# A change to a kernel

A Trainium2 kernel in Tile for eight cores. Each change is traced through the code before it is run; then its result is given, and at the end why.

## The reference

~~~python
import numpy as np
import jax
import jax.numpy as jnp
def _softmax(x, axis=-1):
    return jax.nn.softmax(x, axis=axis)
def _gelu(x):
    return jax.nn.gelu(x, approximate=True)
def _silu(x):
    return jax.nn.silu(x)
def _sigmoid(x):
    return jax.nn.sigmoid(x)
def _layernorm(x, axis=-1, eps=1e-05):
    m = jnp.mean(x, axis=axis, keepdims=True)
    v = jnp.var(x, axis=axis, keepdims=True)
    return (x - m) / jnp.sqrt(v + eps)
def _scatter_add(tgt, idx, src, axis=0):
    return tgt.at[idx].add(src)
def _segment_sum(src, seg, n):
    return jax.ops.segment_sum(src, seg, n)
kernel_name = 'mk_seq_preln_d1_jaxref_r8_80a1b8'
def setup_float32(seed: int=0):
    np.random.seed(seed)
    _w = jnp.asarray
    def _L0_attn_setup():
        import jax, jax.numpy as jnp
        import numpy as np
        HEAD_NUM = 16
        key = jax.random.key(0)
        ks = jax.random.split(key, 9)
        B, S, D = (4, 256, 128)
        def xavier(k, shape):
            limit = jnp.sqrt(6.0 / (shape[0] + shape[1]))
            return jax.random.uniform(k, shape, jnp.float32, -limit, limit)
        return {'x': jax.random.normal(ks[0], (B, S, D), jnp.float32), 'Wq': xavier(ks[1], (D, D)), 'bq': jnp.zeros((D,), jnp.float32), 'Wk': xavier(ks[2], (D, D)), 'bk': jnp.zeros((D,), jnp.float32), 'Wv': xavier(ks[3], (D, D)), 'bv': jnp.zeros((D,), jnp.float32), 'Wo': xavier(ks[4], (D, D)), 'bo': jnp.zeros((D,), jnp.float32)}
    _L0_attn_in = _L0_attn_setup()
    def _L0_ffn_setup():
        import jax, jax.numpy as jnp
        import numpy as np
        B, S, D, F, E = (2, 256, 128, 512, 8)
        LN_EPS = 1e-05
        def _layer_norm(x, gamma, beta):
            mu = jnp.mean(x, axis=-1, keepdims=True)
            var = jnp.mean(jnp.square(x - mu), axis=-1, keepdims=True)
            return (x - mu) * jax.lax.rsqrt(var + LN_EPS) * gamma + beta
        key = jax.random.key(0)
        ks = jax.random.split(key, 8)
        def xavier(k, shape):
            fan_in, fan_out = (shape[-1], shape[-2])
            a = jnp.sqrt(6.0 / (fan_in + fan_out))
            return jax.random.uniform(k, shape, jnp.float32, -a, a)
        return {'tgt': jax.random.normal(ks[0], (B, S, D), jnp.float32), 'Wr': xavier(ks[1], (E, D)), 'br': jnp.zeros((E,), jnp.float32), 'W1': xavier(ks[2], (E, F, D)), 'b1': jnp.zeros((E, F), jnp.float32), 'W2': xavier(ks[3], (E, D, F)), 'b2': jnp.zeros((E, D), jnp.float32), 'gamma': jnp.ones((D,), jnp.float32), 'beta': jnp.zeros((D,), jnp.float32)}
    _L0_ffn_in = _L0_ffn_setup()
    _d = {'L0_attn_x': _L0_attn_in['x'], 'L0_attn_Wq': _L0_attn_in['Wq'], 'L0_attn_bq': _L0_attn_in['bq'], 'L0_attn_Wk': _L0_attn_in['Wk'], 'L0_attn_bk': _L0_attn_in['bk'], 'L0_attn_Wv': _L0_attn_in['Wv'], 'L0_attn_bv': _L0_attn_in['bv'], 'L0_attn_Wo': _L0_attn_in['Wo'], 'L0_attn_bo': _L0_attn_in['bo'], 'L0_ffn_Wr': _L0_ffn_in['Wr'], 'L0_ffn_br': _L0_ffn_in['br'], 'L0_ffn_W1': _L0_ffn_in['W1'], 'L0_ffn_b1': _L0_ffn_in['b1'], 'L0_ffn_W2': _L0_ffn_in['W2'], 'L0_ffn_b2': _L0_ffn_in['b2'], 'L0_ffn_gamma': _L0_ffn_in['gamma'], 'L0_ffn_beta': _L0_ffn_in['beta']}
    _x0 = _d['L0_attn_x']
    _d['L0_attn_x'] = jax.random.normal(jax.random.fold_in(jax.random.key(0), 1), (8, 512, 128), dtype=_x0.dtype)
    del _x0
    return _d
def reference_float32(L0_attn_x, L0_attn_Wq, L0_attn_bq, L0_attn_Wk, L0_attn_bk, L0_attn_Wv, L0_attn_bv, L0_attn_Wo, L0_attn_bo, L0_ffn_Wr, L0_ffn_br, L0_ffn_W1, L0_ffn_b1, L0_ffn_W2, L0_ffn_b2, L0_ffn_gamma, L0_ffn_beta):
    def _L0_attn_ref(x, Wq, bq, Wk, bk, Wv, bv, Wo, bo):
        import jax, jax.numpy as jnp
        import numpy as np
        HEAD_NUM = 16
        B, S, D = x.shape
        H = HEAD_NUM
        hd = D // H
        def proj(W, b):
            return (x @ W.T + b).reshape(B, S, H, hd).transpose(0, 2, 1, 3)
        Q, K, V = (proj(Wq, bq), proj(Wk, bk), proj(Wv, bv))
        scale = 1.0 / jnp.sqrt(jnp.float32(hd))
        scores = jnp.einsum('bhqd,bhkd->bhqk', Q, K) * scale
        attn = jax.nn.softmax(scores, axis=-1)
        out = jnp.einsum('bhqk,bhkd->bhqd', attn, V)
        out = out.transpose(0, 2, 1, 3).reshape(B, S, D)
        return out @ Wo.T + bo
    def _L0_ffn_ref(tgt, Wr, br, W1, b1, W2, b2, gamma, beta):
        import jax, jax.numpy as jnp
        import numpy as np
        B, S, D, F, E = (2, 256, 128, 512, 8)
        LN_EPS = 1e-05
        def _layer_norm(x, gamma, beta):
            mu = jnp.mean(x, axis=-1, keepdims=True)
            var = jnp.mean(jnp.square(x - mu), axis=-1, keepdims=True)
            return (x - mu) * jax.lax.rsqrt(var + LN_EPS) * gamma + beta
        logits = jnp.einsum('bsd,ed->bse', tgt, Wr) + br
        top_v, top_i = jax.lax.top_k(logits, 2)
        top_w = jax.nn.softmax(top_v, axis=-1)
        n_exp = logits.shape[-1]
        router_w = jnp.sum(jax.nn.one_hot(top_i, n_exp, dtype=top_w.dtype) * top_w[..., None], axis=-2)
        h = jnp.einsum('bsd,efd->bsef', tgt, W1) + b1
        h = jax.nn.relu(h)
        o = jnp.einsum('bsef,edf->bsed', h, W2) + b2
        tgt2 = jnp.einsum('bsed,bse->bsd', o, router_w)
        return _layer_norm(tgt + tgt2, gamma, beta)
    x = L0_attn_x
    x = x + _L0_attn_ref(_layernorm(x, axis=-1), L0_attn_Wq, L0_attn_bq, L0_attn_Wk, L0_attn_bk, L0_attn_Wv, L0_attn_bv, L0_attn_Wo, L0_attn_bo)
    x = x + _L0_ffn_ref(_layernorm(x, axis=-1), L0_ffn_Wr, L0_ffn_br, L0_ffn_W1, L0_ffn_b1, L0_ffn_W2, L0_ffn_b2, L0_ffn_gamma, L0_ffn_beta)
    return x
_drawn_inputs = setup_float32
def setup_float32(seed=0):
    import zlib
    import numpy as np
    out = dict(_drawn_inputs(seed))
    spreads = {'L0_attn_bq': (0.0, 0.478),
     'L0_attn_bk': (0.0, 0.8),
     'L0_attn_bv': (0.0, 0.1),
     'L0_attn_bo': (0.0, 0.1),
     'L0_ffn_br': (0.0, 0.1),
     'L0_ffn_b1': (0.0, 0.1),
     'L0_ffn_b2': (0.0, 0.1),
     'L0_ffn_gamma': (1.0, 0.2),
     'L0_ffn_beta': (0.0, 0.1)}
    factors = {}
    for name, (base, spread) in spreads.items():
        noise = np.random.default_rng([zlib.crc32(name.encode()), seed]).standard_normal(out[name].shape)
        drawn = base * np.exp(spread * noise) if base else spread * noise
        out[name] = jnp.asarray(drawn.astype(out[name].dtype))
    for name, factor in factors.items():
        out[name] = (out[name] * factor).astype(out[name].dtype)
    return out
def setup_inputs():
    return {k: jnp.asarray(v).astype(jnp.bfloat16) for k, v in setup_float32(0).items()}
def reference(**inputs):
    out = reference_float32(**{k: v.astype(jnp.float32) for k, v in inputs.items()})
    return jax.tree.map(lambda v: v.astype(jnp.bfloat16), out)
~~~

## The kernel

This version passes the check below.

~~~python
import contextlib
import ml_dtypes
import numpy as np
import concourse.bass as bass
import concourse.tile as tile
from concourse import mybir
F32 = mybir.dt.float32
BF = mybir.dt.bfloat16
I32 = mybir.dt.int32
U32 = mybir.dt.uint32
ALU = mybir.AluOpType
AF = mybir.ActivationFunctionType
AX = mybir.AxisListType
ET = mybir.EngineType
PSUM = bass.MemoryType.PSUM
SCALE = float(1.0 / np.sqrt(8.0))
EPS = 1e-5
SAFE = 60.0
def input_shard_spec():
    m = ("core_a", "core_b", "hbm")
    return {
        "L0_attn_x": (m, None, None),
        "L0_ffn_W1": (m, None, None),
        "L0_ffn_W2": (m, None, None),
        "L0_ffn_b1": (m, None),
    }
class Plan:
    CAPS = {"s": 3, "o": 3, "v": 2, "y": 1, "x": 8}
    QUEUES = ("PE", "ACT", "DVE", "POOL")
    def __init__(self, slots):
        self.slots, self.tasks = slots, []
    def add(self, eng, dur, fn, deps=(), prio=0, cat=None, nb=1, slot=None):
        engs = (eng,) if isinstance(eng, str) else eng
        durs = (dur,) if isinstance(dur, (int, float)) else dur
        t = dict(engs=engs, durs=durs, fn=fn, deps=list(deps), prio=prio, cat=cat, nb=nb, slot=slot, users=[], fin=None, eng=None, n=len(self.tasks))
        self.tasks.append(t)
        return t
    @staticmethod
    def lat(a, b):
        if a == b:
            return 0 if a == "PE" else 130
        return 200 if a == "PE" else 180 if b == "PE" else 140
    def released(self, holder):
        if holder is None:
            return 0
        if holder["fin"] is None or any(u["fin"] is None for u in holder["users"]):
            return None
        return max([holder["fin"]] + [u["fin"] + 180 for u in holder["users"]])
    def run(self):
        free = dict.fromkeys(self.QUEUES, 0)
        slots = {c: [] for c in self.slots}
        banks = [None] * 8
        todo = list(self.tasks)
        while todo:
            best = None
            for t in todo:
                if any(d["fin"] is None for d in t["deps"]):
                    continue
                at, pick = 0, []
                if t["slot"]:
                    h = slots[t["slot"]]
                    if len(h) >= self.slots[t["slot"]]:
                        at = self.released(h[-self.slots[t["slot"]]])
                        if at is None:
                            continue
                if t["cat"]:
                    known = sorted((r, i) for i, r in enumerate(map(self.released, banks)) if r is not None)
                    if len(known) < t["nb"]:
                        continue
                    pick = [i for _, i in known[:t["nb"]]]
                    at = max(at, known[t["nb"] - 1][0])
                    mine = [self.released(b) for b in banks if b and b["cat"] == t["cat"]]
                    cap = 6 if t["cat"] == "o" and not any(o["cat"] == "s" for o in todo) else self.CAPS[t["cat"]]
                    over = len(mine) + t["nb"] - cap
                    if over > 0:
                        rel = sorted(r for r in mine if r is not None)
                        if len(rel) < over:
                            continue
                        at = max(at, rel[over - 1])
                opt = None
                for e, d in zip(t["engs"], t["durs"]):
                    es = self.QUEUES if e == "ALL" else () if e == "NET" else (e,)
                    b = max([at] + [free[x] for x in es] + [w["fin"] + self.lat(w["eng"], e) for w in t["deps"]])
                    if opt is None or b + d < opt[1]:
                        opt = (b, b + d, e, es)
                key = (opt[0], t["prio"], t["n"])
                if best is None or key < best[0]:
                    best = (key, t, opt, pick)
            assert best is not None, [t["n"] for t in todo]
            _, t, (b, f, e, es), pick = best
            t["start"], t["fin"], t["eng"], t["banks"] = b, f, e, pick
            for x in es:
                free[x] = f
            for i in pick:
                banks[i] = t
            if t["slot"]:
                slots[t["slot"]].append(t)
            todo.remove(t)
        for t in sorted(self.tasks, key=lambda t: (t["start"], t["n"])):
            t["fn"](t)
def kernel(tc, ins, outs):
    nc = tc.nc
    out = outs[0]
    I = {k[3:]: v for k, v in ins.items()}
    x = I["attn_x"]
    V, G, A, T = nc.vector, nc.gpsimd, nc.scalar, nc.tensor
    tab = np.zeros((128, 280), np.float32)
    tab[:, 0:128] = np.eye(128)
    for p in range(128):
        tab[p, 128 + 8 * (p // 8):128 + 8 * (p // 8) + 8] = 1.0
        tab[p, 256 + p // 8] = 1.0
        tab[p, 272:280] = np.arange(8)
    tab_d = nc.inline_tensor(tab, name="tabd")
    idb_d = nc.inline_tensor(np.eye(128).astype(ml_dtypes.bfloat16), name="idbd")
    with contextlib.ExitStack() as st:
        cp = st.enter_context(tc.tile_pool(name="const", bufs=1))
        wk = st.enter_context(tc.tile_pool(name="work", bufs=4))
        wk3 = st.enter_context(tc.tile_pool(name="work3", bufs=4))
        wp = st.enter_context(tc.tile_pool(name="wprob", bufs=8))
        bank = st.enter_context(tc.tile_pool(name="bank", bufs=1, space=PSUM))
        B = [bank.tile([128, 512], F32, name=f"bank{i}") for i in range(8)]
        def view(i, shape=(128, 512), dt=F32):
            n = int(np.prod(shape[1:]))
            ap = B[i][:].bitcast(BF)[:, 0:n] if dt == BF else B[i][:, 0:n]
            return ap.rearrange("p (a b) -> p a b", b=shape[2]) if len(shape) == 3 else ap
        x_sb = cp.tile([128, 4, 128], BF, name="x_sb")
        nc.sync.dma_start(out=x_sb[:], in_=x[0].rearrange("(p c) d -> p c d", p=128))
        identb = cp.tile([128, 128], BF, name="identb")
        nc.scalar.dma_start(out=identb[:], in_=idb_d[:, :])
        wsm = cp.tile([128, 4, 128], BF, name="wsm")
        nc.sync.dma_start(out=wsm[:, 1, :], in_=I["attn_Wk"][:, :])
        nc.scalar.dma_start(out=wsm[:, 0, :], in_=I["attn_Wq"][:, :])
        A.preload_act_table_set("natural_log_exp_and_others")
        bqk = cp.tile([128, 2], BF, name="bqk")
        nc.gpsimd.dma_start(out=bqk[:, 1:2], in_=I["attn_bk"][:].rearrange("(p o) -> p o", o=1))
        nc.gpsimd.dma_start(out=bqk[:, 0:1], in_=I["attn_bq"][:].rearrange("(p o) -> p o", o=1))
        nc.sync.dma_start(out=wsm[:, 2, :], in_=I["attn_Wv"][:, :])
        cst = cp.tile([128, 280], F32, name="cst")
        nc.sync.dma_start(out=cst[:], in_=tab_d[:, :])
        W1s = cp.tile([128, 4, 128], BF, name="W1s")
        nc.sync.dma_start(out=W1s[:], in_=I["ffn_W1"][0].rearrange("(fi p) d -> p fi d", p=128))
        W2s = cp.tile([128, 512], BF, name="W2s")
        nc.sync.dma_start(out=W2s[:], in_=I["ffn_W2"][0])
        def bcast(name, ap, n):
            t = cp.tile([128, n], BF, name=name)
            nc.sync.dma_start(out=t[:], in_=ap.partition_broadcast(128))
            return t
        bvB = bcast("bvB", I["attn_bv"][:], 128)
        b1r = cp.tile([4, 128], BF, name="b1r")
        nc.sync.dma_start(out=b1r[:], in_=I["ffn_b1"][0].rearrange("(fi p) -> fi p", p=128))
        nc.sync.dma_start(out=wsm[:, 3, :], in_=I["attn_Wo"][:, :])
        wr = cp.tile([8, 128], BF, name="wr")
        nc.sync.dma_start(out=wr[:], in_=I["ffn_Wr"][:, :])
        br = cp.tile([8, 1], BF, name="br")
        nc.sync.dma_start(out=br[:], in_=I["ffn_br"][:].rearrange("(p o) -> p o", o=1))
        boB = bcast("boB", I["attn_bo"][:], 128)
        b2p = cp.tile([128, 128], BF, name="b2p")
        G.memset(b2p[:], 0.0)
        nc.sync.dma_start(out=b2p[0:8, :], in_=I["ffn_b2"][:, :])
        gammaB = bcast("gammaB", I["ffn_gamma"][:], 128)
        betaB = bcast("betaB", I["ffn_beta"][:], 128)
        identf = cst[:, 0:128]
        hmask = cst[:, 256:272]
        iota8 = cst[:, 272:280]
        warm = cp.tile([128, 512], BF, name="warm")
        V.memset(warm[:], 0.0)
        epst = cp.tile([128, 1], F32, name="epst")
        G.memset(epst[:], EPS)
        onesb = cp.tile([128, 128], BF, name="onesb")
        G.memset(onesb[:], 1.0)
        Va = cp.tile([128, 4, 16, 9], BF, name="Va")
        G.memset(Va[:], 1.0)
        mhalf = cp.tile([128, 1], F32, name="mhalf")
        G.memset(mhalf[:], -0.5)
        econst = cp.tile([128, 1], F32, name="econst")
        G.memset(econst[:], float(np.e))
        xas, rbps = [], []
        for i in range(4):
            t = cp.tile([128, 128], F32, name=f"xa{i}")
            G.memset(t[:, 127:128], 1.0)
            xas.append(t)
            t = cp.tile([128, 128], BF, name=f"rbp{i}")
            G.memset(t[:], 0.0)
            rbps.append(t)
        aslow = cp.tile([128, 4, 16, 8], BF, name="aslow")
        G.memset(aslow[:], 0.0)
        Kzs = [cp.tile([128, 512], BF, name=f"Kz{h}") for h in range(16)]
        ybufs = [cp.tile([128, 128], BF, name=f"yb{c}") for c in range(4)]
        everys = [cp.tile([128, 8, 128], BF, name=f"every{c}") for c in range(4)]
        wown = [cp.tile([128, 512], BF, name=f"wown{i}") for i in range(2)]
        W1T = cp.tile([128, 8, 512], BF, name="W1T")
        W2T = cp.tile([128, 8, 512], BF, name="W2T")
        cc = st.enter_context(tc.collective(replica_groups=[list(range(8))], shared_outs=[W1T[:], W2T[:]] + [e[:] for e in everys], sems=6))
        def share(i, dst, src):
            cc.remote_dma_broadcast_einops(dst, src, remote_sem=cc.sems[i], repeat="R p f -> S p R f")
            cc.wait_inc(cc.sems[i], 16, acquire=[dst])
        st1 = cp.tile([128, 4, 6], F32, name="st1")
        mv1 = cp.tile([128, 4, 2], F32, name="mv1")
        rs1 = cp.tile([128, 4], F32, name="rs1")
        xn = cp.tile([128, 4, 128], BF, name="xn")
        bqkf = cp.tile([128, 2], F32, name="bqkf")
        G.tensor_copy(out=bqkf[:], in_=bqk[:])
        WT = cp.tile([128, 4, 128], BF, name="WT")
        xnT = cp.tile([128, 512], BF, name="xnT")
        KT = cp.tile([128, 512], BF, name="KT")
        QT = cp.tile([128, 512], BF, name="QT")
        with tc.manual_schedule(engines={ET.PE, ET.DVE, ET.Activation}):
            pd = view(7)
            for _ in range(7):
                T.matmul(pd, lhsT=warm[:, 0:128], rhs=warm[:], start=True, stop=True)
            for a in range(2):
                cs = slice(2 * a, 2 * a + 2)
                for c in (2 * a, 2 * a + 1):
                    V.bn_stats(out=st1[:, c, :], in_=x_sb[:, c, :])
                for c in (2 * a, 2 * a + 1):
                    V.bn_aggr(out=mv1[:, c, :], in_=st1[:, c, :])
                A.activation(rs1[:, cs], mv1[:, cs, 1], AF.Ln, bias=epst[:])
                A.activation(rs1[:, cs], rs1[:, cs], AF.Exp, scale=-0.5)
            pw = view(0, (128, 2, 128), BF)
            for i in range(2):
                T.transpose(pw[:, i, :], wsm[:, i, :], identb[:])
            A.copy(WT[:, 0:2, :], pw)
            pxs = []
            for a in range(2):
                px = view(1 + a, (128, 256), BF)
                pxs.append(px)
                for c in (2 * a, 2 * a + 1):
                    V.tensor_scalar(out=xn[:, c, :], in0=x_sb[:, c, :], scalar1=mv1[:, c, 0:1], scalar2=rs1[:, c:c + 1], op0=ALU.subtract, op1=ALU.mult)
                    T.transpose(px[:, 128 * (c % 2):128 * (c % 2) + 128], xn[:, c, :], identb[:])
            for a in range(2):
                V.tensor_copy(out=xnT[:, 256 * a:256 * a + 256], in_=pxs[a])
            pk, pq, pk2 = view(3), view(4), view(5)
            for o, i in ((pk2, 1), (pq, 0), (pk, 1)):
                for a in range(2):
                    s = slice(256 * a, 256 * a + 256)
                    T.matmul(o[:, s], lhsT=WT[:, i, :], rhs=xnT[:, s], start=True, stop=True)
            A.activation(QT[:], pq, AF.Identity, bias=bqkf[:, 0:1])
            V.tensor_scalar(out=Kzs[0][:], in0=pk2, scalar1=bqkf[:, 1:2], scalar2=hmask[:, 0:1], op0=ALU.add, op1=ALU.mult)
            A.activation(KT[:], pk, AF.Identity, bias=bqkf[:, 1:2])
        W1p = cp.tile([128, 4, 128], BF, name="W1p")
        WrT = cp.tile([128, 8], F32, name="WrT")
        blkb = cp.tile([128, 128], BF, name="blkb")
        qsq = cp.tile([128, 2, 512], BF, name="qsq")
        unsafe_i = cp.tile([128, 1], I32, name="unsafe_i")
        xb = cp.tile([128, 4, 128], F32, name="xb")
        nmx = cp.tile([128, 2], F32, name="nmx")
        wrp = cp.tile([8, 128], F32, name="wrp")
        wrf = cp.tile([8, 128], F32, name="wrf")
        sfl = cp.tile([128, 1], BF, name="sfl")
        def slow(t):
            fl = nc.values_load(unsafe_i[0:1, 0:1], min_val=0, max_val=1, skip_runtime_bounds_check_because="0/1 flag")
            with tc.If(fl != 0):
                with tc.For_i(0, 16, 1) as h:
                    Ks = wk.tile([128, 512], BF, name="sKz")
                    V.tensor_scalar(out=Ks[:], in0=KT[:], scalar1=hmask[:, bass.ds(h, 1)], scalar2=None, op0=ALU.mult)
                    for c in range(4):
                        s = view(t["banks"][0])
                        T.matmul(s[:], lhsT=QT[:, c * 128:(c + 1) * 128], rhs=Ks[:], start=True, stop=True)
                        m = wk.tile([128, 1], F32, name="sm")
                        V.reduce_max(out=m[:], in_=s[:], axis=AX.X)
                        nm = wk.tile([128, 1], F32, name="snm")
                        V.tensor_scalar(out=nm[:], in0=m[:], scalar1=-SCALE, scalar2=None, op0=ALU.mult)
                        Ps = wk.tile([128, 512], BF, name="sP")
                        A.activation(Ps[:], s[:], AF.Exp, scale=SCALE, bias=nm[:])
                        pt = view(t["banks"][1], (128, 4, 128), BF)
                        for kt in range(4):
                            T.transpose(pt[:, kt, :], Ps[:, kt * 128:(kt + 1) * 128], identb[:])
                        PT = wk.tile([128, 4, 128], BF, name="sPT")
                        V.tensor_copy(out=PT[:], in_=pt[:])
                        o = view(t["banks"][2], (128, 9))
                        for kt in range(4):
                            T.matmul(o[:], lhsT=PT[:, kt, :], rhs=Va[:, kt, bass.ds(h, 1), :].rearrange("p o k -> p (o k)"), start=(kt == 0), stop=(kt == 3))
                        r = wk.tile([128, 1], F32, name="sr")
                        V.reciprocal(r[:], o[:, 8:9])
                        V.tensor_scalar(out=aslow[:, c, bass.ds(h, 1), :].rearrange("p o k -> p (o k)"), in0=o[:, 0:8], scalar1=r[:], scalar2=None, op0=ALU.mult)
        plan = Plan({"P": 8, "hs": 4})
        add = plan.add
        downs = []
        EITHER, RELU, WCP = ("DVE", "ACT"), (600, 480), (335, 480)
        H = {}
        def ps(key, t, shape=(128, 512), dt=F32):
            H[key] = view(t["banks"][0], shape, dt)
            return H[key]
        masks = []
        for h in range(16):
            masks.append(add("DVE", 0, lambda _: None) if h < 1 else add("DVE", 265, lambda _, h=h: V.tensor_scalar(out=Kzs[h][:], in0=KT[:], scalar1=hmask[:, h:h + 1], scalar2=None, op0=ALU.mult), prio=-1 + h * 0.4))
        def f_pvv(t):
            pvv = ps("pvv", t, (128, 4, 128))
            for c in range(4):
                T.matmul(pvv[:, c, :], lhsT=xnT[:, c * 128:(c + 1) * 128], rhs=WT[:, 2, :], start=True, stop=True)
        def f_va(_):
            V.tensor_tensor(out=Va[:, :, :, 0:8], in0=H["pvv"][:].rearrange("p c (h e) -> p c h e", e=8),
                            in1=bvB[:].rearrange("p (h e) -> p h e", e=8).unsqueeze(1).to_broadcast([128, 4, 16, 8]), op=ALU.add)
        def f_pw2(t):
            p = ps("pw2", t, (128, 2, 128), BF)
            for i in range(2):
                T.transpose(p[:, i, :], wsm[:, 2 + i, :], identb[:])
        t_pw2 = add("PE", 132, f_pw2, prio=1, cat="o")
        t_wt2 = add("DVE", 202, lambda _: V.tensor_copy(out=WT[:, 2:4, :], in_=H["pw2"][:]), [t_pw2], prio=0.1)
        t_pw2["users"] = [t_wt2]
        t_pvv = add("PE", 264, f_pvv, [t_wt2], prio=1, cat="o")
        t_va = add("DVE", 602, f_va, [t_pvv], prio=0.5)
        t_pvv["users"] = [t_va]
        def f_w1p(_):
            G.tensor_tensor(out=W1p[:, :, 0:127], in0=W1s[:, :, 0:127], in1=W1s[:, :, 127:128].to_broadcast([128, 4, 127]), op=ALU.subtract)
        def f_pb1(t):
            pb1 = ps("pb1", t, (128, 4), BF)
            T.transpose(pb1[:], b1r[:], identb[0:4, 0:4])
        def f_tr(i):
            def f(t):
                p = ps("pt%d" % i, t, (128, 4, 128), BF)
                for j in range(4):
                    T.transpose(p[:, j, :], W1p[:, j, :] if i == 0 else W2s[:, 128 * j:128 * j + 128], identb[:])
            return f
        def cpy(t, out, in_):
            if t["eng"] == "DVE":
                V.tensor_copy(out=out, in_=in_)
            else:
                A.copy(out, in_)
        t_w1p = add("POOL", 1105, f_w1p, prio=1)
        t_xb = add("POOL", 990, lambda _: G.tensor_tensor(out=xb[:], in0=x_sb[:], in1=boB[:].unsqueeze(1).to_broadcast([128, 4, 128]), op=ALU.add), prio=9)
        t_pb1 = add("PE", 13, f_pb1, prio=2, cat="o")
        t_pb1c = add("DVE", 70, lambda _: V.tensor_copy(out=W1p[:, :, 127], in_=H["pb1"][:]), [t_pb1], prio=2)
        t_pb1["users"] = [t_pb1c]
        for i in (1, 0):
            t = add("PE", 264, f_tr(i), [t_w1p, t_pb1c] if i == 0 else [], prio=2, cat="o")
            t2 = add(EITHER, WCP, lambda t, i=i: cpy(t, wown[i][:], H["pt%d" % i][:].rearrange("p i f -> p (i f)")), [t], prio=2)
            t["users"] = [t2]
            t_sh = add("POOL", 150, lambda _, i=i: share(i, (W1T if i == 0 else W2T)[:], wown[i][:]), [t2], prio=0)
            H["sh", i] = add("NET", 5500, lambda _: None, [t_sh])
        t_bk = add("POOL", 230, lambda _: G.tensor_copy(out=blkb[:], in_=cst[:, 128:256]), prio=3)
        rm = []
        for i in range(2):
            t_q = add("POOL", 1107, lambda _, i=i: G.tensor_tensor(out=qsq[:, i, :], in0=(QT, KT)[i][:], in1=(QT, KT)[i][:], op=ALU.mult), prio=3)
            t_pn = add("PE", 264, lambda t, i=i: T.matmul(ps(("pn", i), t)[:], lhsT=blkb[:], rhs=qsq[:, i, :], start=True, stop=True), [t_bk, t_q], prio=3, cat="o")
            t_rm = add("DVE", 600, lambda _, i=i: V.reduce_max(out=nmx[:, i:i + 1], in_=H["pn", i][:], axis=AX.X), [t_pn], prio=3)
            t_pn["users"] = [t_rm]
            rm.append(t_rm)
        t = add("DVE", 70, lambda _: V.tensor_tensor(out=nmx[:, 0:1], in0=nmx[:, 0:1], in1=nmx[:, 1:2], op=ALU.mult), rm, prio=3)
        t = add("DVE", 70, lambda _: V.tensor_scalar(out=sfl[:], in0=nmx[:, 0:1], scalar1=(SAFE / SCALE) ** 2, scalar2=None, op0=ALU.is_le), [t], prio=3)
        t_pf = add("PE", 13, lambda t: T.matmul(ps("pf", t)[:, 0:1], lhsT=onesb[:], rhs=sfl[:], start=True, stop=True), [t], prio=3, cat="o")
        t_uns = add("DVE", 66, lambda _: V.tensor_scalar(out=unsafe_i[:], in0=H["pf"][:, 0:1], scalar1=127.5, scalar2=None, op0=ALU.is_lt), [t_pf], prio=3)
        t_pf["users"] = [t_uns]
        def f_wr(_):
            G.tensor_copy(out=wrf[:], in_=wr[:])
            G.tensor_scalar(out=wrp[:, 0:127], in0=wrf[:, 0:127], scalar1=wrf[:, 127:128], scalar2=None, op0=ALU.subtract)
            G.tensor_copy(out=wrp[:, 127:128], in_=br[:])
        t_wr = add("POOL", 1200, f_wr, prio=4)
        t_pwr = add("PE", 13, lambda t: T.transpose(ps("pwr", t, (128, 8))[:], wrp[:], identf[0:8, 0:8]), [t_wr], prio=4, cat="o")
        t_wrT = add("DVE", 73, lambda _: V.tensor_copy(out=WrT[:], in_=H["pwr"][:]), [t_pwr], prio=4)
        t_pwr["users"] = [t_wrT]
        def f_score(c, h):
            def f(t):
                s = ps(("sc", c, h), t, (128, 4, 128))
                for kt in range(4):
                    T.matmul(s[:, kt, :], lhsT=Kzs[h][:, kt * 128:(kt + 1) * 128], rhs=QT[:, c * 128:(c + 1) * 128], start=True, stop=True)
            return f
        def f_exp(c, h):
            def f(_):
                P = H["P", c, h] = wp.tile([128, 4, 128], BF, name="P")
                A.activation(P[:], H["sc", c, h][:], AF.Exp, scale=SCALE)
            return f
        def f_pv(c, h):
            def f(t):
                if h == 0:
                    ps(("pv", c), t, (128, 16, 9))
                for kt in range(4):
                    T.matmul(H["pv", c][:, h, :], lhsT=H["P", c, h][:, kt, :], rhs=Va[:, kt, h, :], start=(kt == 0), stop=(kt == 3))
            return f
        def chain(c, last):
            N = {}
            p0 = 1 + c * 0.01
            def tile_(n, shape, dt=F32, pool=wk):
                N[n] = pool.tile(list(shape), dt, name=n)
                return N[n]
            def dve(dur, fn, deps, prio=p0):
                return add("DVE", dur, lambda _: fn(), deps, prio)
            pvt = H["t_pv", c]
            t_rec = dve(165, lambda: V.reciprocal(tile_("rec", (128, 16))[:], H["pv", c][:, :, 8]), [pvt])
            t_at = dve(202, lambda: V.tensor_tensor(out=tile_("at", (128, 16, 8), BF)[:], in0=H["pv", c][:, :, 0:8], in1=N["rec"][:].unsqueeze(2).to_broadcast([128, 16, 8]), op=ALU.mult), [t_rec])
            H["t_pv0", c]["users"] = [t_rec, t_at]
            t_cp = dve(202, lambda: V.copy_predicated(N["at"][:].rearrange("p h e -> p (h e)"), unsafe_i[:].to_broadcast([128, 128]), aslow[:, c].rearrange("p h e -> p (h e)")), [t_at, H["slow"]])
            def pe(dur, fn, deps, cat="o", prio=-4):
                return add("PE", dur, fn, deps, prio, cat=cat)
            t_pt = pe(66, lambda t: T.transpose(ps(("pt", c), t, (128, 128), BF)[:], N["at"][:].rearrange("p h e -> p (h e)"), identb[:]), [t_cp])
            t_aT = dve(131, lambda: V.tensor_copy(out=tile_("aT", (128, 128), BF)[:], in_=H["pt", c][:]), [t_pt])
            t_pt["users"] = [t_aT]
            t_po = pe(66, lambda t: T.matmul(ps(("po", c), t, (128, 128))[:], lhsT=N["aT"][:], rhs=WT[:, 3, :], start=True, stop=True), [t_aT])
            t_x1 = dve(202, lambda: V.tensor_tensor(out=tile_("x1", (128, 128))[:], in0=H["po", c][:], in1=xb[:, c, :], op=ALU.add), [t_po, t_xb])
            t_po["users"] = [t_x1]
            def ln(xname, pre, dep):
                t = dve(202, lambda: V.bn_stats(out=tile_(pre + "s6", (128, 6))[:], in_=N[xname][:]), [dep])
                t_mv = dve(75, lambda: V.bn_aggr(out=tile_(pre + "mv", (128, 2))[:], in_=N[pre + "s6"][:]), [t])
                if last:
                    t = add("ACT", 188, lambda _: A.activation(tile_(pre + "rt", (128, 1))[:], N[pre + "mv"][:, 1:2], AF.Ln, bias=epst[:]), [t_mv], -1)
                    t = add("ACT", 94, lambda _: A.activation(tile_(pre + "rs", (128, 1))[:], N[pre + "rt"][:], AF.Exp, scale=-0.5), [t], -1)
                else:
                    t = dve(69, lambda: V.tensor_scalar(out=tile_(pre + "rt", (128, 1))[:], in0=N[pre + "mv"][:, 1:2], scalar1=EPS, scalar2=None, op0=ALU.add), [t_mv])
                    t = add("POOL", 505, lambda _: G.tensor_tensor(out=tile_(pre + "rs", (128, 1))[:], in0=N[pre + "rt"][:], in1=mhalf[:], op=ALU.pow), [t], 0)
                return t_mv, t
            _, t_rs = ln("x1", "a", t_x1)
            xa = xas[c]
            t_xa = dve(256, lambda: V.tensor_scalar(out=xa[:, 0:127], in0=N["x1"][:, 0:127], scalar1=N["amv"][:, 0:1], scalar2=N["ars"][:], op0=ALU.subtract, op1=ALU.mult), [t_rs])
            t_xn2 = add("POOL", 763, lambda _: G.tensor_scalar(out=tile_("xn2", (128, 128))[:], in0=N["x1"][:], scalar1=N["amv"][:, 0:1], scalar2=N["ars"][:], op0=ALU.subtract, op1=ALU.mult), [t_rs], 3)
            t_x1b = add("POOL", 381, lambda _: G.tensor_tensor(out=tile_("x1b", (128, 128))[:], in0=N["x1"][:], in1=betaB[:], op=ALU.add), [t_x1], 4)
            t_pxa = pe(130, lambda t: T.transpose(ps(("pxa", c), t, (128, 128))[:], xa[:], identf), [t_xa])
            t_xaT = dve(198, lambda: V.tensor_copy(out=tile_("xaT", (128, 128))[:], in_=H["pxa", c][:]), [t_pxa])
            t_xaTb = add("ACT" if last else "POOL", 200 if last else 230, lambda t: (A.copy if last else G.tensor_copy)(tile_("xaTb", (128, 128), BF)[:], N["xaT"][:]), [t_xaT], 0)
            t_pxa["users"] = [t_xaT]
            t_pl = pe(30, lambda t: T.matmul(ps(("pl", c), t, (128, 8))[:], lhsT=N["xaT"][:], rhs=WrT[:], start=True, stop=True), [t_xaT, t_wrT])
            t_lg = dve(73, lambda: V.tensor_copy(out=tile_("lg", (128, 8))[:], in_=H["pl", c][:]), [t_pl])
            t_pl["users"] = [t_lg]
            t_mx = dve(77, lambda: V.max(out=tile_("mx", (128, 8))[:], in_=N["lg"][:]), [t_lg])
            t_nd = dve(69, lambda: V.tensor_tensor(out=tile_("nd", (128, 1))[:], in0=N["mx"][:, 1:2], in1=N["mx"][:, 0:1], op=ALU.subtract), [t_mx])
            if last:
                t_ex = add("ACT", 94, lambda _: A.activation(tile_("ex", (128, 1))[:], N["nd"][:], AF.Exp), [t_nd], -1)
            else:
                t_ex = add("POOL", 505, lambda _: G.tensor_tensor(out=tile_("ex", (128, 1))[:], in0=econst[:], in1=N["nd"][:], op=ALU.pow), [t_nd], 0)
            t_ix = dve(77, lambda: V.max_index(out=tile_("ix", (128, 8), U32)[:], in_max=N["mx"][:], in_values=N["lg"][:]), [t_mx])
            t_ixf = dve(70, lambda: V.tensor_copy(out=tile_("ixf", (128, 2))[:], in_=N["ix"][:, 0:2]), [t_ix])
            t_o1 = dve(130, lambda: V.tensor_scalar(out=tile_("o1", (128, 8))[:], in0=iota8, scalar1=N["ixf"][:, 1:2], scalar2=None, op0=ALU.is_equal), [t_ixf])
            t_od = dve(130, lambda: V.scalar_tensor_tensor(out=tile_("od", (128, 8))[:], in0=iota8, scalar=N["ixf"][:, 0:1], in1=N["o1"][:], op0=ALU.is_equal, op1=ALU.subtract), [t_o1])
            t_e1 = dve(69, lambda: V.tensor_scalar(out=tile_("e1", (128, 1))[:], in0=N["ex"][:], scalar1=1.0, scalar2=None, op0=ALU.add), [t_ex])
            t_w0 = dve(75, lambda: V.reciprocal(tile_("w0", (128, 1))[:], N["e1"][:]), [t_e1])
            rbp = rbps[c]
            t_rb = dve(130, lambda: V.scalar_tensor_tensor(out=rbp[:, 0:8], in0=N["od"][:], scalar=N["w0"][:], in1=N["o1"][:], op0=ALU.mult, op1=ALU.add), [t_od, t_w0])
            def f_pr(t, g):
                if g == 0:
                    N["xr"] = [wk.tile([128, 4, 128], BF, name=f"xr{i}") for i in range(2)]
                pr = ps(("pr", c, g), t, (128, 4, 128))
                for i in range(4):
                    e = 4 * g + i
                    T.matmul(pr[:, i, :], lhsT=rbp[:, e:e + 1].to_broadcast([128, 128]), rhs=identb[:], start=True, stop=True)
            t_xr = []
            for g in range(2):
                t_pr = pe(270, lambda t, g=g: f_pr(t, g), [t_rb])
                t = dve(602, lambda g=g: V.tensor_tensor(out=N["xr"][g][:], in0=H["pr", c, g][:], in1=N["xaTb"][:].unsqueeze(1).to_broadcast([128, 4, 128]), op=ALU.mult), [t_pr, t_xaTb])
                t_pr["users"] = [t]
                t_xr.append(t)
            q0 = 4 + c * 0.1
            t_prt = pe(66, lambda t: T.transpose(ps(("prt", c), t, (128, 128), BF)[:], rbp[:], identb[:]), [t_rb], prio=q0)
            t_rT = dve(131, lambda: V.tensor_copy(out=tile_("rT", (128, 128), BF)[:], in_=H["prt", c][:]), [t_prt], prio=q0)
            t_prt["users"] = [t_rT]
            def f_b2(t):
                ps(("Y", c), t, (128, 128))
                T.matmul(H["Y", c][:], lhsT=N["rT"][:], rhs=b2p[:], start=True, stop=False, skip_group_check=True)
            t_b2 = pe(66, f_b2, [t_rT], "y", q0)
            prev = t_b2
            for e in range(8):
                def f_up(t, e=e):
                    hp = ps(("hp", c, e), t, (128, 4, 128))
                    for i in range(4):
                        T.matmul(hp[:, i, :], lhsT=W1T[:, e, 128 * i:128 * i + 128], rhs=N["xr"][e // 4][:, e % 4, :], start=True, stop=True)
                def f_relu(t, e=e):
                    hs = wk3.tile([128, 4, 128], BF, name="hs")
                    N["hs", e] = hs
                    if t["eng"] == "DVE":
                        V.tensor_scalar(out=hs[:], in0=H["hp", c, e][:], scalar1=0.0, scalar2=None, op0=ALU.max)
                    else:
                        A.activation(hs[:], H["hp", c, e][:], AF.Relu)
                def f_down(e=e):
                    for i in range(4):
                        T.matmul(H["Y", c][:], lhsT=N["hs", e][:, i, :], rhs=W2T[:, e, 128 * i:128 * i + 128], start=False, stop=(e == 7 and i == 3), skip_group_check=True)
                back = [downs[-4]] if len(downs) >= 4 else []
                t_up = pe(270, f_up, [t_xr[e // 4], H["sh", 0]] + back, "o", q0 + 0.01 * e + 0.005)
                t_re = add(EITHER, RELU, f_relu, [t_up], 2 + q0 + 0.01 * e, slot="hs")
                t_up["users"] = [t_re]
                t_dn = add("PE", 270, lambda _, f=f_down: f(), [t_re, prev, H["sh", 1]], q0 + 0.01 * e)
                t_re["users"] = [t_dn]
                downs.append(t_dn)
                prev = t_dn
            t_z = dve(202, lambda: V.tensor_tensor(out=tile_("z", (128, 128))[:], in0=H["Y", c][:], in1=N["xn2"][:], op=ALU.add), [prev, t_xn2])
            t_b2["users"] = [t_z]
            t_mv, t_rs = ln("z", "b", t_z)
            t_zc = dve(263, lambda: V.scalar_tensor_tensor(out=tile_("zc", (128, 128))[:], in0=N["z"][:], scalar=N["bmv"][:, 0:1], in1=gammaB[:], op0=ALU.subtract, op1=ALU.mult), [t_mv])
            t_y = dve(263, lambda: V.scalar_tensor_tensor(out=ybufs[c][:], in0=N["zc"][:], scalar=N["brs"][:], in1=N["x1b"][:], op0=ALU.mult, op1=ALU.add), [t_zc, t_rs, t_x1b])
            def f_out(_):
                share(2 + c, everys[c][:], ybufs[c][:])
                nc.sync.dma_start(out=out[:, :, :].rearrange("b (p c) d -> c p b d", p=128)[c], in_=everys[c][:])
            add("POOL", 150, f_out, [t_y], 0)
        H["slow"] = add("ALL", 1000, slow, [t_uns], prio=-9, cat="x", nb=3)
        for c in range(4):
            prev_pv = None
            for h in range(16):
                u = 16 * c + h
                t_s = add("PE", 270, f_score(c, h), [masks[h]], prio=-3 + u * 0.001, cat="s")
                t_e = add("ACT", 480, f_exp(c, h), [t_s] + [H["slow"]] * (u == 16), prio=-2, slot="P")
                t_s["users"] = [t_e]
                t_v = add("PE", 102, f_pv(c, h), [t_e, t_va] + ([prev_pv] if prev_pv else []), prio=0.5, cat="v" if h == 0 else None)
                t_e["users"] = [t_v]
                if h == 0:
                    H["t_pv0", c] = t_v
                prev_pv = t_v
                if u == 12:
                    H["t_pv6"] = t_v
            H["t_pv", c] = prev_pv
        H["slow"]["deps"].append(H["t_pv6"])
        for c in range(4):
            chain(c, c == 3)
        with tc.manual_schedule(engines={ET.PE, ET.DVE, ET.Activation, ET.Pool}):
            plan.run()
~~~

## The check

Each version is built for the chip and then run in the instruction-level simulator with its race detector on. The run must end, and the outputs must be finite and agree with the reference within bounds. A version can fail by a data race, a semaphore race, a deadlock, NaN or inf, wrong values, a read of memory that it has not written, or a refusal by the build. The simulator fills memory that was never written with NaN and refuses most reads of bytes that still belong to an earlier tile. Tile gives a tile its slot at its first write; tiles of one tag take their slots in the order in which the code first writes them, while other ready work may be reordered; a deadlock over slots is found when the kernel is built. The race detector takes semaphore waits and drains, with what follows from them, as order. Queue order serves between TensorE's matmuls and transposes, except in the row-tile case below; on another engine it does not order a compute instruction's write after an earlier compute instruction's read, whatever the distance. It also counts as data races, when nothing orders them, two engines on one PSUM bank and 32-partition quadrant, reads included; two matmuls from different row tiles of one tiling mode into one bank and quadrant; and two Pool instructions in which different Q7 cores both read or both write the same 16 partitions, the cores being counted from each operand's start partition. A wait on an engine's compute instruction covers its earlier compute instructions. Most reads of SBUF or PSUM bytes last written under another tensor's name are refused, padding included.

## Change 1, to the kernel above

~~~diff
--- before.py
+++ after.py
@@ -25,10 +25,10 @@
         "L0_ffn_b1": (m, None),
     }
 class Plan:
-    CAPS = {"s": 3, "o": 3, "v": 2, "y": 1, "x": 8}
+    CAPS = {"s": 5, "o": 3, "v": 2, "y": 1, "x": 8}
     QUEUES = ("PE", "ACT", "DVE", "POOL")
     def __init__(self, slots):
-        self.slots, self.tasks = slots, []
+        self.slots, self.tasks, self.held = slots, [], {}
     def add(self, eng, dur, fn, deps=(), prio=0, cat=None, nb=1, slot=None):
         engs = (eng,) if isinstance(eng, str) else eng
         durs = (dur,) if isinstance(dur, (int, float)) else dur
@@ -40,16 +40,17 @@
         if a == b:
             return 0 if a == "PE" else 130
         return 200 if a == "PE" else 180 if b == "PE" else 140
-    def released(self, holder):
+    def released(self, holder, k=0):
         if holder is None:
             return 0
-        if holder["fin"] is None or any(u["fin"] is None for u in holder["users"]):
+        users = holder["users"][k:k + 1] if holder["cat"] == "s" else holder["users"]
+        if holder["fin"] is None or any(u["fin"] is None for u in users):
             return None
-        return max([holder["fin"]] + [u["fin"] + 180 for u in holder["users"]])
+        return max([holder["fin"]] + [u["fin"] + 180 for u in users])
     def run(self):
         free = dict.fromkeys(self.QUEUES, 0)
         slots = {c: [] for c in self.slots}
-        banks = [None] * 8
+        banks = [(self.held.get(i), 0) for i in range(8)]
         todo = list(self.tasks)
         while todo:
             best = None
@@ -64,12 +65,12 @@
                         if at is None:
                             continue
                 if t["cat"]:
-                    known = sorted((r, i) for i, r in enumerate(map(self.released, banks)) if r is not None)
+                    known = sorted((r, i) for i, r in enumerate(self.released(*b) for b in banks) if r is not None)
                     if len(known) < t["nb"]:
                         continue
                     pick = [i for _, i in known[:t["nb"]]]
                     at = max(at, known[t["nb"] - 1][0])
-                    mine = [self.released(b) for b in banks if b and b["cat"] == t["cat"]]
+                    mine = [self.released(*b) for b in banks if b[0] and b[0]["cat"] == t["cat"]]
                     cap = 6 if t["cat"] == "o" and not any(o["cat"] == "s" for o in todo) else self.CAPS[t["cat"]]
                     over = len(mine) + t["nb"] - cap
                     if over > 0:
@@ -91,8 +92,8 @@
             t["start"], t["fin"], t["eng"], t["banks"] = b, f, e, pick
             for x in es:
                 free[x] = f
-            for i in pick:
-                banks[i] = t
+            for k, i in enumerate(pick):
+                banks[i] = (t, k)
             if t["slot"]:
                 slots[t["slot"]].append(t)
             todo.remove(t)
@@ -104,12 +105,13 @@
     I = {k[3:]: v for k, v in ins.items()}
     x = I["attn_x"]
     V, G, A, T = nc.vector, nc.gpsimd, nc.scalar, nc.tensor
-    tab = np.zeros((128, 280), np.float32)
+    tab = np.zeros((128, 284), np.float32)
     tab[:, 0:128] = np.eye(128)
     for p in range(128):
         tab[p, 128 + 8 * (p // 8):128 + 8 * (p // 8) + 8] = 1.0
         tab[p, 256 + p // 8] = 1.0
         tab[p, 272:280] = np.arange(8)
+        tab[p, 280 + (p % 32) // 8] = 1.0
     tab_d = nc.inline_tensor(tab, name="tabd")
     idb_d = nc.inline_tensor(np.eye(128).astype(ml_dtypes.bfloat16), name="idbd")
     with contextlib.ExitStack() as st:
@@ -135,7 +137,7 @@
         nc.gpsimd.dma_start(out=bqk[:, 1:2], in_=I["attn_bk"][:].rearrange("(p o) -> p o", o=1))
         nc.gpsimd.dma_start(out=bqk[:, 0:1], in_=I["attn_bq"][:].rearrange("(p o) -> p o", o=1))
         nc.sync.dma_start(out=wsm[:, 2, :], in_=I["attn_Wv"][:, :])
-        cst = cp.tile([128, 280], F32, name="cst")
+        cst = cp.tile([128, 284], F32, name="cst")
         nc.sync.dma_start(out=cst[:], in_=tab_d[:, :])
         W1s = cp.tile([128, 4, 128], BF, name="W1s")
         nc.sync.dma_start(out=W1s[:], in_=I["ffn_W1"][0].rearrange("(fi p) d -> p fi d", p=128))
@@ -230,13 +232,10 @@
             for a in range(2):
                 V.tensor_copy(out=xnT[:, 256 * a:256 * a + 256], in_=pxs[a])
             pk, pq, pk2 = view(3), view(4), view(5)
-            for o, i in ((pk2, 1), (pq, 0), (pk, 1)):
-                for a in range(2):
-                    s = slice(256 * a, 256 * a + 256)
+            for a in range(2):
+                s = slice(256 * a, 256 * a + 256)
+                for o, i in ((pk2, 1), (pq, 0), (pk, 1)):
                     T.matmul(o[:, s], lhsT=WT[:, i, :], rhs=xnT[:, s], start=True, stop=True)
-            A.activation(QT[:], pq, AF.Identity, bias=bqkf[:, 0:1])
-            V.tensor_scalar(out=Kzs[0][:], in0=pk2, scalar1=bqkf[:, 1:2], scalar2=hmask[:, 0:1], op0=ALU.add, op1=ALU.mult)
-            A.activation(KT[:], pk, AF.Identity, bias=bqkf[:, 1:2])
         W1p = cp.tile([128, 4, 128], BF, name="W1p")
         WrT = cp.tile([128, 8], F32, name="WrT")
         blkb = cp.tile([128, 128], BF, name="blkb")
@@ -281,9 +280,15 @@
         def ps(key, t, shape=(128, 512), dt=F32):
             H[key] = view(t["banks"][0], shape, dt)
             return H[key]
-        masks = []
-        for h in range(16):
-            masks.append(add("DVE", 0, lambda _: None) if h < 1 else add("DVE", 265, lambda _, h=h: V.tensor_scalar(out=Kzs[h][:], in0=KT[:], scalar1=hmask[:, h:h + 1], scalar2=None, op0=ALU.mult), prio=-1 + h * 0.4))
+        t_qt = add("ACT", 571, lambda _: A.activation(QT[:], pq, AF.Identity, bias=bqkf[:, 0:1]), prio=-9)
+        t_kt = add("ACT", 571, lambda _: A.activation(KT[:], pk, AF.Identity, bias=bqkf[:, 1:2]), [t_qt], prio=-9)
+        masks = [add("DVE", 719, lambda _: V.tensor_scalar(out=Kzs[0][:], in0=pk2, scalar1=bqkf[:, 1:2], scalar2=hmask[:, 0:1], op0=ALU.add, op1=ALU.mult), prio=-9)]
+        for i, t in ((3, t_kt), (4, t_qt), (5, masks[0])):
+            plan.held[i] = dict(cat=None, fin=0, users=[t])
+        for h in range(1, 16):
+            masks.append(add("DVE", 265, lambda _, h=h: V.tensor_scalar(out=Kzs[h][:], in0=KT[:], scalar1=hmask[:, h:h + 1], scalar2=None, op0=ALU.mult), [t_kt], prio=-1 + h * 0.4))
+        KTm = cp.tile([128, 4, 512], BF, name="KTm")
+        qms = [add("DVE", 265, lambda _, j=j: V.tensor_scalar(out=KTm[:, j, :], in0=KT[:], scalar1=cst[:, 280 + j:281 + j], scalar2=None, op0=ALU.mult), [masks[15]], prio=8) for j in range(4)]
         def f_pvv(t):
             pvv = ps("pvv", t, (128, 4, 128))
             for c in range(4):
@@ -291,14 +296,15 @@
         def f_va(_):
             V.tensor_tensor(out=Va[:, :, :, 0:8], in0=H["pvv"][:].rearrange("p c (h e) -> p c h e", e=8),
                             in1=bvB[:].rearrange("p (h e) -> p h e", e=8).unsqueeze(1).to_broadcast([128, 4, 16, 8]), op=ALU.add)
-        def f_pw2(t):
-            p = ps("pw2", t, (128, 2, 128), BF)
-            for i in range(2):
-                T.transpose(p[:, i, :], wsm[:, 2 + i, :], identb[:])
-        t_pw2 = add("PE", 132, f_pw2, prio=1, cat="o")
-        t_wt2 = add("DVE", 202, lambda _: V.tensor_copy(out=WT[:, 2:4, :], in_=H["pw2"][:]), [t_pw2], prio=0.1)
-        t_pw2["users"] = [t_wt2]
-        t_pvv = add("PE", 264, f_pvv, [t_wt2], prio=1, cat="o")
+        def f_pw2(i):
+            return lambda t: T.transpose(ps("pw%d" % i, t, (128, 128), BF), wsm[:, i, :], identb[:])
+        wo_here = add("NET", 800, lambda _: None)
+        t_wt = {}
+        for i in (2, 3):
+            t = add("PE", 66, f_pw2(i), [wo_here] if i == 3 else [], prio=1 if i == 2 else 3, cat="o")
+            t_wt[i] = add("DVE", 131, lambda _, i=i: V.tensor_copy(out=WT[:, i, :], in_=H["pw%d" % i]), [t], prio=0.1 if i == 2 else 3)
+            t["users"] = [t_wt[i]]
+        t_pvv = add("PE", 264, f_pvv, [t_wt[2]], prio=1, cat="o")
         t_va = add("DVE", 602, f_va, [t_pvv], prio=0.5)
         t_pvv["users"] = [t_va]
         def f_w1p(_):
@@ -360,9 +366,9 @@
                 P = H["P", c, h] = wp.tile([128, 4, 128], BF, name="P")
                 A.activation(P[:], H["sc", c, h][:], AF.Exp, scale=SCALE)
             return f
-        def f_pv(c, h):
+        def f_pv(c, h, first):
             def f(t):
-                if h == 0:
+                if first:
                     ps(("pv", c), t, (128, 16, 9))
                 for kt in range(4):
                     T.matmul(H["pv", c][:, h, :], lhsT=H["P", c, h][:, kt, :], rhs=Va[:, kt, h, :], start=(kt == 0), stop=(kt == 3))
@@ -385,7 +391,7 @@
             t_pt = pe(66, lambda t: T.transpose(ps(("pt", c), t, (128, 128), BF)[:], N["at"][:].rearrange("p h e -> p (h e)"), identb[:]), [t_cp])
             t_aT = dve(131, lambda: V.tensor_copy(out=tile_("aT", (128, 128), BF)[:], in_=H["pt", c][:]), [t_pt])
             t_pt["users"] = [t_aT]
-            t_po = pe(66, lambda t: T.matmul(ps(("po", c), t, (128, 128))[:], lhsT=N["aT"][:], rhs=WT[:, 3, :], start=True, stop=True), [t_aT])
+            t_po = pe(66, lambda t: T.matmul(ps(("po", c), t, (128, 128))[:], lhsT=N["aT"][:], rhs=WT[:, 3, :], start=True, stop=True), [t_aT, t_wt[3]])
             t_x1 = dve(202, lambda: V.tensor_tensor(out=tile_("x1", (128, 128))[:], in0=H["po", c][:], in1=xb[:, c, :], op=ALU.add), [t_po, t_xb])
             t_po["users"] = [t_x1]
             def ln(xname, pre, dep):
@@ -478,17 +484,31 @@
                 share(2 + c, everys[c][:], ybufs[c][:])
                 nc.sync.dma_start(out=out[:, :, :].rearrange("b (p c) d -> c p b d", p=128)[c], in_=everys[c][:])
             add("POOL", 150, f_out, [t_y], 0)
+        def f_group(c, j):
+            def f(t):
+                for r in range(4):
+                    H["sc", c, 4 * r + j] = view(t["banks"][r], (128, 4, 128))
+                for kt in range(4):
+                    for r in range(4):
+                        q = slice(32 * r, 32 * r + 32)
+                        T.matmul(H["sc", c, 4 * r + j][:, kt, :], lhsT=KTm[q, j, kt * 128:(kt + 1) * 128], rhs=QT[q, c * 128:(c + 1) * 128], start=True, stop=True)
+            return f
         H["slow"] = add("ALL", 1000, slow, [t_uns], prio=-9, cat="x", nb=3)
         for c in range(4):
             prev_pv = None
-            for h in range(16):
-                u = 16 * c + h
-                t_s = add("PE", 270, f_score(c, h), [masks[h]], prio=-3 + u * 0.001, cat="s")
-                t_e = add("ACT", 480, f_exp(c, h), [t_s] + [H["slow"]] * (u == 16), prio=-2, slot="P")
-                t_s["users"] = [t_e]
-                t_v = add("PE", 102, f_pv(c, h), [t_e, t_va] + ([prev_pv] if prev_pv else []), prio=0.5, cat="v" if h == 0 else None)
+            grouped = c >= 2
+            for n in range(16):
+                u = 16 * c + n
+                h = 4 * (n % 4) + n // 4 if grouped else n
+                if not grouped:
+                    t_s = add("PE", 270, f_score(c, h), [masks[h], t_qt] + ([t_s] if u else []), prio=-3 + u * 0.001, cat="s")
+                elif n % 4 == 0:
+                    t_s = add("PE", 500, f_group(c, n // 4), qms + [t_s], prio=-3 + u * 0.001, cat="s", nb=4)
+                t_e = add("ACT", 480, f_exp(c, h), [t_s] + [H["slow"]] * (u == 16), prio=-2 + u * 0.001, slot="P")
+                t_s["users"].append(t_e)
+                t_v = add("PE", 102, f_pv(c, h, n == 0), [t_e, t_va] + ([prev_pv] if prev_pv else []), prio=0.5, cat="v" if n == 0 else None)
                 t_e["users"] = [t_v]
-                if h == 0:
+                if n == 0:
                     H["t_pv0", c] = t_v
                 prev_pv = t_v
                 if u == 12:
~~~

### Trace

1. The diff, hunk by hunk.
- `CAPS["s"]` goes 3 to 5. `self.held` is new. `released(holder, k)` looks only at `users[k]` for cat "s". `banks` becomes (task, k) pairs.
- `tab`/`cst` grow from 280 to 284 columns; column 280+j marks `(p % 32) // 8 == j`.
- The Q/K projection loops are swapped. The evacuations of banks 3, 4, 5 move into the plan as `t_kt`, `t_qt`, `masks[0]`.
- `KTm` [128, 4, 512] is new and written by `qms`.
- `pw2` is split into `pw2`/`pw3`, and `t_po` gains `t_wt[3]`.
- `f_pv` takes `first`. `f_group` issues 32-row matmuls into four banks for c = 2, 3. Scores are chained.

2. Moved writes: who writes QT and KT before each reader? `t_qt` is at start 0 on ACT and ends at 571. `t_kt` could start at 701, but the W2 copy may go in at 571 (343+200=543; ACT end 1051 against DVE 719+335=1054), so `t_kt` runs about 1051 to 1622. The ungrouped scores list `t_qt` (the groups follow them through `t_s`), masks 1 to 15 list `t_kt`, and `qms` list `masks[15]`. The `qsq` task lists neither. POOL runs `f_w1p` at 0 to 1105 (prio 1 beats 3), then `blkb` to 1335, then a share to 1485. So `qsq` 0 starts near 1485 and `qsq` 1 near 2592. Both are emitted after the writes at 0 and 1051, and Tile then supplies the semaphores. The missing edge does no harm at these numbers.

3. Banks 3, 4, 5: can the plan overwrite them early? `plan.held[i] = dict(cat=None, fin=0, users=[t])` makes `released` return None until that reader is scheduled, then its end plus 180. Tile tracks the reads anyway. `b[0]["cat"]` exists in that dict. `pq`, `pk` and `pk2` are not rebound, so the lambdas see the right views. ACT reads banks 3 and 4 while DVE reads 5, so there is no shared bank.

4. Head arithmetic. Head h owns partitions 8h to 8h+7. With h = 4r+j that is 32r+8j onward, and mask column j keeps exactly those rows of quadrant r. `KTm[q, j, ...]` against `QT[q, ...]` contracts 32 rows, 24 of them zero. In the loop n=0..3 gives h=0,4,8,12 with j=0; n=15 gives h=15, j=3. `f_group` fills `H["sc", c, 4r+j]`, and r = n%4 equals the position in `users`, so `released(t, k)` matches bank k to its own exp. The values are right.

5. Legality of the row tiles. lhsT and rhs both start at 0/32/64/96 and the output at partition 0. The Trainium skill's TensorE page allows row tiles at those starts and runs them concurrently. Operands are bf16 in SBUF, the output fp32 in PSUM, 128 columns, and four of them fill a 2 KiB bank.

6. Do row tiles meet in one bank? Within a group, row tile r writes only `t["banks"][r]`, and `pick` holds distinct banks. All four kt writes to a bank come from one row tile; each `start=True` clears bits only, and nothing accumulates. Across groups, a bank may pass from tile r to another r'. Between them stands the exp: `A.activation(P[:], H["sc", c, h][:], ...)` waits for the old matmuls, and the new matmul waits for that ACT read. That is a semaphore chain, not queue order. A bank previously holding full-array work also has an ACT or DVE reader between. The warm-up bank 7 has none, but it is free at time 0 and goes early to full-array tasks that are read.

7. Exp of bank r=0 may run while PE writes other banks: different banks, so no collision.

8. Can the planner stall? `slow` needs 3 known banks. Exp 16 waits for `slow`, so score banks may be held: at most 5 by the cap. The `pv` bank of c=0 is freed by `t_rec` and `t_at`, neither of which waits for `slow` (only `t_cp` does). That leaves 3, since early "o" tasks all drain.

9. P slots: exps from 17 on do not list `slow`, while `pv` 17 needs `pv` 16. Would 8 such exps fill the slots ahead of exp 16? `slow` is ready after `t_pv6`, near 8.5 µs, and `t_uns`, near 6 µs. While PVs still run, PE tends to end past ACT's free time (score at +180 to +450, PV to +552, exp period 480), and exps win. After `pv` 15 only scores remain, ending at +450, so `slow` at prio -9 wins the tie with ACT. By the bank count that is after about two exps, 17 and 18, with one more perhaps running ahead of exp 16. Three of eight slots are used; no stall follows.

10. Groups need 4 banks under cap 5. Score banks drain by exp; exps drain by PV, whose bank is held or obtainable. "o" banks drain because `back` keeps ups four ahead of downs and `hs` has four slots. With y=1 and v=2 there remain 5. No cycle appears. Exps of one group tie in time and `-2 + u * 0.001` keeps them in PV order.

11. PV with `first`: n=0 is h=0 and creates the view. Later heads run in order 0, 4, 8, ..., each a closed start/stop group on its own columns, serialized by `prev_pv`. Another head's cleared bits do not change finished data.

12. Remaining items. `WT[:, 2]` and `WT[:, 3]` are each written before `t_pvv` and `t_po` by listed edges. `wo_here` is only a delay; Tile still waits for the DMA. KTm adds 4 KiB and `cst` 16 bytes per partition, small growth beside 16 KiB of Kz and 16 KiB of W1T/W2T.

13. Weighing. No fault was found. The riskiest new access is the row-tiled write into a bank last used by another row tile, closed by the exp read between them. The unlisted `qsq` dependence rests on planner numbers, which leave about a microsecond. The P-slot margin is the next risk. The forecast is a pass.

Verdict before the run: it passes the check (chance of passing: 77 in 100).

### Result

The version passed the check.

## Why change 1 passed

A near version produced NaN or inf:

~~~text
concourse.bass_interp.WorkerFailure: Worker process crashed during simulation: 1 (exit code 1)
Worker 1 raised bass_rust.NonfiniteError: unnamed has 2 nonfinite elements, 0.1736111111111111%
~~~

From that version to this one:

~~~diff
--- before.py
+++ after.py
@@ -29,5 +29,5 @@
     QUEUES = ("PE", "ACT", "DVE", "POOL")
     def __init__(self, slots):
-        self.slots, self.tasks = slots, []
+        self.slots, self.tasks, self.held = slots, [], {}
     def add(self, eng, dur, fn, deps=(), prio=0, cat=None, nb=1, slot=None):
         engs = (eng,) if isinstance(eng, str) else eng
@@ -51,5 +51,5 @@
         free = dict.fromkeys(self.QUEUES, 0)
         slots = {c: [] for c in self.slots}
-        banks = [(None, 0)] * 8
+        banks = [(self.held.get(i), 0) for i in range(8)]
         todo = list(self.tasks)
         while todo:
@@ -284,4 +284,6 @@
         t_kt = add("ACT", 571, lambda _: A.activation(KT[:], pk, AF.Identity, bias=bqkf[:, 1:2]), [t_qt], prio=-9)
         masks = [add("DVE", 719, lambda _: V.tensor_scalar(out=Kzs[0][:], in0=pk2, scalar1=bqkf[:, 1:2], scalar2=hmask[:, 0:1], op0=ALU.add, op1=ALU.mult), prio=-9)]
+        for i, t in ((3, t_kt), (4, t_qt), (5, masks[0])):
+            plan.held[i] = dict(cat=None, fin=0, users=[t])
         for h in range(1, 16):
             masks.append(add("DVE", 265, lambda _, h=h: V.tensor_scalar(out=Kzs[h][:], in0=KT[:], scalar1=hmask[:, h:h + 1], scalar2=None, op0=ALU.mult), [t_kt], prio=-1 + h * 0.4))
~~~

The easiest break was the projection banks. Their readers `t_kt`, `t_qt` and `masks[0]` now stand in the plan, so the planner's emission order decides what banks 3, 4 and 5 hold when these tasks read them. Tile derives order from the code as emitted; a write emitted before a read simply becomes what is read. Before the change, these evacuations were emitted ahead of `plan.run()`.

By the planner's numbers, `t_qt` holds ACT to 571, the W2 copy to 1051, and `t_kt` starts at 1051. The first score becomes possible at 719+180=899 and is emitted first. In the near version every bank starts as `(None, 0)`. Banks 0 to 2 have gone to `pw2`, `pb1` and `pt1`, so the lowest free bank is 3, that of `pk`. `KT` would then be evacuated from scores.

`plan.held[i] = dict(cat=None, fin=0, users=[t])` with `self.held.get(i)` makes bank 3 unknown until `t_kt` is scheduled; the score takes bank 6 instead.

The message fits: 2 nonfinite elements at 0.1736% means 1152 = 128×9, the size of one head's P·V product. Scores built on a false `KT` overflowing around the exponential is the likely path; the message names no instruction. The rule comes from the code.

On a chip. No chip run of this version is shown, and a pass in the simulator leaves that open.

The trace in hindsight. The forecast was right. Step 3 decided it, and step 2 already held the dangerous number, `t_kt` at 1051. Step 3's "Tile tracks the reads anyway" is false as a second protection: tracking follows emission order, and the near version, under the same tracking, failed. Step 3 also never asked which task would take bank 3 at 899 without the hold. The figures of steps 2 and 12 recount. Step 9's times are too early: `t_va` takes DVE from 1633 to 2235, ahead of mask 1, so exp 1 starts at 3150 and `slow` is ready past 9.4 µs, not 8.5. Its two or three early exps were estimates; the pass settles only that no stall occurred. The pass also closes the unlisted `qsq` edge at these durations.

To carry over. When a PSUM read moves from straight code into a planner that hands out banks, check that the planner counts the bank as held until that read is emitted; automatic dependencies follow emission order and will not restore the intended one.
